# A change to a kernel

A Trainium2 kernel in raw Bass. Each change is traced through the code before it is run; then its result is given, and at the end why.

## The inputs

From the reference program:

~~~python
kernel_name = 'mk_gnn_resnorm_d4_gnn_r16_47c2c6'
~~~

The reference program's inputs, by name, type and shape:

~~~text
x: float32 [12500, 128]
src: int32 [200000]
dst: int32 [200000]
edge_type_8: int32 [200000]
edge_weight: float32 [200000]
L0_gnn_W1: float32 [128, 256]
L0_gnn_W2: float32 [256, 128]
L1_gnn_weight: float32 [4, 128, 128]
L1_gnn_w_comp: float32 [8, 4]
L1_gnn_root_weight: float32 [128, 128]
L1_gnn_bias: float32 [128]
L2_gnn_W: float32 [128, 128]
L2_gnn_b: float32 [128]
L3_gnn_W: float32 [128, 128]
L3_gnn_att_src: float32 [8, 16]
L3_gnn_att_dst: float32 [8, 16]
L3_gnn_bias: float32 [128]
~~~

## The kernel

This version passes the check below. Parts that the changes do not touch are left out, as marked.

~~~python
import numpy as np
from contextlib import ExitStack
import concourse.bass as bass
from concourse import mybir
F32 = mybir.dt.float32
I32 = mybir.dt.int32
BF16 = mybir.dt.bfloat16
ALU = mybir.AluOpType
ACT = mybir.ActivationFunctionType
AX = mybir.AxisListType
P = 128
N = 12500
# ... lines 13 to 96 left out
def gnn_kernel(nc, x, src, dst, edge_type_8, edge_weight, W1, W2, Vb, w_comp, root, bias1,
# ... lines 98 to 100 left out
    with ctx:
        def sb(name, shape, dt=F32):
            return ctx.enter_context(nc.sbuf_tensor(name, shape, dt))
        def sem(name):
            if name not in sems:
                sems[name] = ctx.enter_context(nc.semaphore(name))
            return sems[name]
# ... lines 108 to 113 left out
        body = nc.dram_tensor("body", (NPAD, ROW7), F32, kind="Internal").ap()
# ... lines 115 to 125 left out
        ring = sb("ring", [P, RING, K, ROW5])
# ... lines 127 to 144 left out
        fast = sb("fast", [P, 1])
        slow = sb("slow", [P, 1])
        wround = sb("wround", [P, 1])
        rounds = sb("rounds", [1, 4], I32)
# ... lines 149 to 205 left out
        for name in ("load", "copied", "made", "fin", "dve", "pe", "act", "pool", "issued",
                     "slot", "staged", "g0", "g1", "g2", "g3", "g4", "g5", "g6", "l0", "l1", "l2", "l3", "l4", "l5", "l6", "selected", "added",
# ... lines 208 to 226 left out
        with nc.Block() as block:
# ... lines 228 to 289 left out
            def _(dve):
# ... lines 291 to 341 left out
                c(nc.vector.tensor_scalar(fast[:, :], psum[:, 3, 0:1], 0.0, None, ALU.is_equal))
                c(nc.vector.tensor_scalar(slow[:, :], fast[:, :], -1.0, 1.0, ALU.mult, ALU.add))
# ... lines 344 to 407 left out
        after = [2 * CELLS]
# ... lines 409 to 412 left out
        srcwin, code, rank, whole = (in_state(EC) for _ in range(4))
# ... lines 414 to 454 left out
        def edge_tables(table):
# ... lines 456 to 723 left out
            with nc.Block() as block:
                @block.vector
                def _(dve):
# ... lines 727 to 763 left out
                    c(nc.vector.tensor_scalar(fast[:, :], psum[:, 7, 0:1], 0.0, fast[:, :],
                                              ALU.is_equal, ALU.mult))
                    c(nc.vector.tensor_scalar(slow[:, :], fast[:, :], -1.0, 1.0, ALU.mult, ALU.add))
                    for i, most in ((0, TILES), (1, ONE), (2, CHUNKS), (3, E // ONE)):
                        c(nc.vector.tensor_scalar(rounds[0:1, i:i + 1], slow[0:1, :], float(most - 1), 1.0,
                                                  ALU.mult, ALU.add))
                    c(nc.vector.tensor_scalar(tabW, tabW, fast[:, :], None, ALU.mult))
# ... lines 771 to 819 left out
        def unsorted_sum(table, from_T, to_T, weighted=True, clear_acc=True):
            key = small[:, 2:3]
            start_rounds(clear_acc=clear_acc)
            with nc.Fori(0, nc.values_load(rounds[0:1, 0:1], min_val=1, max_val=TILES)):
                with nc.Block() as block:
                    @block.vector
                    def _(dve):
                        c = Chain(dve, "dve")
                        c(nc.vector.tensor_copy(base_i[:, NG:NG + 1], wround[0:1, :]))
                        c(nc.vector.tensor_scalar(small[:, 1:2], fast[:, :], OFF, wround[:, :],
# ... lines 830 to 832 left out
                with nc.Fori(0, nc.values_load(rounds[0:1, 2:3], min_val=1, max_val=CHUNKS)) as e:
# ... lines 834 to 869 left out
        after[0] = 2 * CELLS
# ... lines 871 to 1060 left out
        def forward_setup():
            rel = dstrel[:, 0:FS * FK]
            with nc.Block() as block:
# ... lines 1064 to 1074 left out
                def _(dve):
# ... lines 1076 to 1090 left out
                    c(nc.vector.tensor_scalar(rel, rel, 1.0, fast[:, :], ALU.add, ALU.mult))
# ... lines 1092 to 1306 left out
        def typed_setup():
            rel = dstrel[:, 0:RE]
            with nc.Block() as block:
# ... lines 1310 to 1318 left out
                def _(dve):
# ... lines 1320 to 1333 left out
                    c(nc.vector.tensor_scalar(rel, rel, 1.0, fast[:, :], ALU.add, ALU.mult))
# ... lines 1335 to 1830 left out
        def project(kind):
            with nc.Block() as block:
# ... lines 1833 to 1938 left out
                def _(dve):
# ... lines 1940 to 2025 left out
                    if kind == "rel":
                        c = Chain(dve, "dve")
                        c(nc.vector.memset(state[:, RW1:(1 + BASES) * RW1], 0.0))
                        c(nc.vector.tensor_scalar(comp[:, :], comp[:, :], fast[:, :], None, ALU.mult))
# ... lines 2030 to 2121 left out
        def row_factor(kind):
            with nc.Block() as block:
                @block.vector
                def _(dve):
                    c = Chain(dve, "dve")
                    n, f, y, z, m = (rown[:, i, :] for i in (0, 1, 2, 3, 4))
                    if kind == "log":
                        c(nc.vector.tensor_scalar(z, n, EPS, None, ALU.add))
                        c(nc.vector.reciprocal(z, z))
                        c(nc.vector.scalar_tensor_tensor(out=n, in0=n, scalar=float(D), in1=z,
                                                         op0=ALU.mult, op1=ALU.mult))
                    c(nc.vector.tensor_scalar(n, n, 1e-30, None, ALU.max))
                    nc.vector.memset(small[:, 8:9], 0.0).then_inc(sem("var"), 1)
                    dve.wait_ge(sem("sdev"), 1)
                    if kind == "log":
                        c(nc.vector.tensor_scalar(y, n, CLIP, None, ALU.min))
                        c(nc.vector.tensor_tensor(z, y, y, ALU.mult))
                        c(nc.vector.tensor_scalar(f, z, 1 / 9, 1 / 7, ALU.mult, ALU.add))
                        for a in (1 / 5, 1 / 3, 1.0):
                            c(nc.vector.tensor_tensor(f, f, z, ALU.mult))
                            c(nc.vector.tensor_scalar(f, f, a, None, ALU.add))
                        c(nc.vector.tensor_scalar(z, y, -1.0, 1.0, ALU.mult, ALU.add))
                        c(nc.vector.reciprocal(z, z))
                        c(nc.vector.tensor_scalar(y, y, 1.0, None, ALU.add))
                        c(nc.vector.tensor_tensor(y, y, z, ALU.mult))
                        nc.vector.memset(small[:, 8:9], 0.0).then_inc(sem("var"), 1)
                        dve.wait_ge(sem("sdev"), 2)
                        c(nc.vector.reciprocal(z, n))
                        c(nc.vector.scalar_tensor_tensor(out=y, in0=y, scalar=0.5, in1=z,
                                                         op0=ALU.mult, op1=ALU.mult))
                        c(nc.vector.tensor_scalar(m, n, 0.1, None, ALU.is_lt))
                        c(nc.vector.tensor_tensor(f, f, m, ALU.mult))
                        c(nc.vector.tensor_scalar(m, m, -1.0, 1.0, ALU.mult, ALU.add))
                        c(nc.vector.tensor_tensor(y, y, m, ALU.mult))
                        c(nc.vector.tensor_tensor(f, f, y, ALU.add))
                    else:
                        c(nc.vector.tensor_scalar(y, n, 15.0, None, ALU.min))
                        c(nc.vector.reciprocal(z, n))
                        nc.vector.memset(small[:, 8:9], 0.0).then_inc(sem("var"), 1)
                        dve.wait_ge(sem("sdev"), 2)
                        c(nc.vector.tensor_tensor(f, y, z, ALU.mult))
                @block.scalar
                def _(act):
                    act.wait_ge(sem("var"), 1)
                    nc.scalar.activation(rown[:, 0, :], rown[:, 0, :], ACT.Sqrt).then_inc(sem("sdev"), 1)
                    act.wait_ge(sem("var"), 2)
                    nc.scalar.activation(rown[:, 2, :], rown[:, 2, :], ACT.Ln if kind == "log" else ACT.Tanh
                                         ).then_inc(sem("sdev"), 1)
            fence()
        att_at = {"acc": 0, "tout": 0}
        def in_att(words, where="tout", parts=P):
            area = acc[:, :] if where == "acc" else tout_flat
            at, att_at[where] = att_at[where], att_at[where] + words
            assert att_at[where] <= area.shape[1], (where, att_at)
            return area[0:parts, at:at + words]
        def by_chunk(ap):
            return ap.rearrange("p (k j) -> p k j", k=K)
        att_rows = [by_chunk(ring_flat[:, w * K * ROW6:(w + 1) * K * ROW6]) for w in range(3)]
        att_rows += [by_chunk(in_att(K * ROW6, "acc")) for _ in range(TURN - 3)]
        sel_of = [sel[:, 0, :, :], sel[:, 1, :, :], Wrel[:, :, :], by_chunk(weights[:, :])]
        sel_of += [by_chunk(in_att(K * WIN, "acc")) for _ in range(TURN - 4)]
        sel_b = [by_chunk(in_att(GE // 2, "acc").bitcast(BF16)) for _ in range(3)]
        sel_edge = [by_chunk(in_att(GE // 2, "acc").bitcast(BF16)) for _ in range(3)]
        node_row = [in_att(ROW7, "acc") for _ in range(TURN)]
        att_idx = in_att(TURN * K, "acc").bitcast(I32).rearrange("p (w k) -> p w k", k=K)
        starts_T = [in_att(P, parts=K * HEADS) for _ in range(TURN)]
        runmax = in_att(P, parts=K * HEADS)
        logits = in_att(K * HEADS)
        runlast = in_att(K * 9).rearrange("p (k c) -> p k c", c=9)
        last_parts = in_att(K * 28 // 2).bitcast(BF16)[:, 0:K * 27].rearrange("p (k s c) -> p k s c", s=3, c=9)
        last_rest = in_att(K * 9).rearrange("p (k c) -> p k c", c=9)
        target_parts = in_att(3 * HEADS).bitcast(BF16).rearrange("p (s c) -> p s c", s=3)
        target_rest = in_att(2 * HEADS)
        cand = in_att(K * HEADS).rearrange("p (k h) -> p k h", h=HEADS)
        absent = in_att(K)
        groupmax = in_att(HEADS)
        elog = in_att(K * HEADS)
        elog2 = in_att(K * HEADS)
        def attention_setup():
            with nc.Block() as block:
                @block.vector
                def _(dve):
                    c = Chain(dve, "dve")
                    c(nc.vector.tensor_scalar(small[:, 1:2], slow[:, :], float(NPAD - P), None, ALU.mult))
                    c(nc.vector.tensor_scalar(small[:, 2:3], fast[:, :], -BIG, None, ALU.mult))
                    c(nc.vector.tensor_scalar(base[:, :], dbase[:, :], fast[:, :], small[:, 1:2],
                                              ALU.mult, ALU.add))
                    c(nc.vector.tensor_copy(base_i[:, 0:NG], base[0:1, :]))
                    c(nc.vector.tensor_tensor(
                        dstrel[:, 0:CHUNKS].rearrange("p (g k) -> p g k", k=K),
                        dstT[:, 0:CHUNKS].rearrange("p (g k) -> p g k", k=K),
                        base[:, :].unsqueeze(2).to_broadcast([P, NG, K]), ALU.subtract))
            fence()
        def edge_by_edge():
            ends = tout_flat[0:1, 0:2].bitcast(I32)
            at = 8
            row_s = tout_flat[0:1, at:at + ROW6]
            at += ROW6
            row_d = tout_flat[0:1, at:at + HEADS]
            at += HEADS
            total = tout_flat[0:1, at:at + ROW7]
            at += ROW7
            logit = tout_flat[0:1, at:at + HEADS]
            at += HEADS
            most = tout_flat[0:1, at:at + HEADS]
            at += HEADS
            below = tout_flat[0:1, at:at + 2 * HEADS]
            at += 2 * HEADS
            factor = tout_flat[0:1, at:at + 2 * HEADS]
            def by_head(ap):
                return ap.rearrange("p (h c) -> p h c", c=CH)
            def spread_heads(ap):
                return ap.unsqueeze(2).to_broadcast([1, HEADS, CH])
            with nc.Fori(0, nc.values_load(rounds[0:1, 3:4], min_val=1, max_val=E // ONE)) as i:
                with nc.Fori(0, nc.values_load(rounds[0:1, 1:2], min_val=1, max_val=ONE)) as j:
                    with nc.Block() as block:
                        @block.sync
                        def _(sp):
                            e = i * ONE + j
                            sp.dma_start(ends[:, 0:1], src[bass.ds(e, 1)].rearrange("(a n) -> a n", a=1)
                                         ).then_inc(sem("load"), 16)
                            sp.dma_start(ends[:, 1:2], dst[bass.ds(e, 1)].rearrange("(a n) -> a n", a=1)
                                         ).then_inc(sem("load"), 16)
                            sp.wait_ge(sem("load"), 32)
                            s = sp.value_load(ends[0:1, 0:1], min_val=0, max_val=N - 1)
                            d = sp.value_load(ends[0:1, 1:2], min_val=0, max_val=N - 1)
                            sp.dma_start(row_s, att_table[bass.ds(s, 1), :]).then_inc(sem("load"), 16)
                            sp.dma_start(row_d, att_table[bass.ds(d, 1), AD:AD + HEADS]
                                         ).then_inc(sem("load"), 16)
                            sp.dma_start(total, body[bass.ds(d, 1), :]).then_inc(sem("load"), 16)
                            sp.wait_ge(sem("added"), 1)
                            sp.dma_start(body[bass.ds(d, 1), :], total).then_inc(sem("load"), 16)
                            sp.wait_ge(sem("load"), 96)
                        @block.scalar
                        def _(act):
                            act.wait_ge(sem("below"), 1)
                            nc.scalar.activation(factor, below, ACT.Exp).then_inc(sem("fac"), 1)
                        @block.vector
                        def _(dve):
                            c = Chain(dve, "dve")
                            dve.wait_ge(sem("load"), 80)
                            c(nc.vector.tensor_tensor(logit, row_s[:, DEN:DEN + HEADS], row_d, ALU.add))
                            c(nc.vector.scalar_tensor_tensor(out=logit, in0=logit, scalar=NEG, in1=logit,
                                                             op0=ALU.mult, op1=ALU.max))
                            c(nc.vector.tensor_scalar(logit, logit, slow[0:1, :], small[0:1, 2:3],
                                                      ALU.mult, ALU.add))
                            c(nc.vector.tensor_tensor(most, total[:, ME:ROW7], logit, ALU.max))
                            nc.vector.tensor_tensor(below[:, 0:HEADS], total[:, ME:ROW7], most, ALU.subtract)
                            nc.vector.tensor_tensor(below[:, HEADS:2 * HEADS], logit, most, ALU.subtract
                                                    ).then_inc(sem("below"), 1)
                            dve.wait_ge(sem("fac"), 1)
                            gain = factor[:, HEADS:2 * HEADS]
                            c(nc.vector.tensor_scalar(gain, gain, slow[0:1, :], None, ALU.mult))
                            for old, new, by in ((by_head(total[:, 0:D]), by_head(row_s[:, 0:D]), spread_heads),
                                                 (total[:, DEN:DEN + HEADS], None, None)):
                                f, g = (by(factor[:, 0:HEADS]), by(gain)) if by else (factor[:, 0:HEADS], gain)
                                if new is not None:
                                    c(nc.vector.tensor_tensor(new, new, g, ALU.mult))
                                c(nc.vector.tensor_tensor(old, old, f, ALU.mult))
                                c(nc.vector.tensor_tensor(old, old, g if new is None else new, ALU.add))
                            nc.vector.tensor_copy(total[:, ME:ROW7], most).then_inc(sem("added"), 1)
                    fence()
        def attention_pass():
            sT = psum[0:K * HEADS, 0, 0:P]
            rB = psum[:, 1, 0:K * HEADS]
            nM = psum[:, 2, 0:K * 9].rearrange("p (k c) -> p k c", c=9)
# ... lines 2288 to 2563 left out
                            pe.wait_ge(sem("selTc"), n + 1)
                            pe.wait_ge(sem("logit"), n)
                            for k in range(K):
                                for p in range(3):
                                    last = nc.tensor.matmul(aE[:, k, :], sel_edge[PAIR[w]][:, k, :],
                                                            target_parts[:, p, :],
                                                            start=(p == 0), stop=(p == 2))
                            last.then_inc(sem("atedge"), 1)
                    def maxima_to_nodes(i):
                        n, w, _ = ahead(i, 2)
                        if there(n):
                            pe.wait_ge(sem("runlast"), n + 1)
                            pe.wait_ge(sem("targets"), n)
                            for k in range(K):
                                for p in range(3):
                                    last = nc.tensor.matmul(nM[:, k, :], sel_b[PAIR[w]][:, k, :],
                                                            last_parts[:, k, p, :],
                                                            start=(p == 0), stop=(p == 2))
                            last.then_inc(sem("nodemax"), 1)
                    def group_sums(i):
                        n, w, _ = ahead(i, 0)
                        if there(n):
                            pe.wait_ge(sem("msg"), n + 1)
                            pe.wait_ge(sem("rowcopy"), n)
                            for k in range(K):
                                last = nc.tensor.matmul(oW, sel_of[w][:, k, :], att_rows[w][:, k, 0:ROW5],
                                                        start=(k == 0), stop=(k == K - 1))
                            last.then_inc(sem("slot"), 1)
                    def step(i):
                        turn_logits(i)
                        turn_maxima(i)
                        turn_selection(i)
                        values_to_edges(i)
                        maxima_to_nodes(i)
                        group_sums(i)
                    every_group(pe, step, -3)
            fence()
        def shared_nodes():
            spot = [0]
            def part(words, parts=HG):
                at, spot[0] = spot[0], spot[0] + words
                assert spot[0] <= NPAD
                return acc[0:parts, at:at + words]
            own = [part(ROW7) for _ in range(2)]
            here = [part(ROW7) for _ in range(2)]
            node_f = [part(1) for _ in range(2)]
            node_i = [part(1).bitcast(I32) for _ in range(2)]
            picked = [part(HG) for _ in range(2)]
            same = [part(NG) for _ in range(2)]
            other = [part(NG) for _ in range(2)]
            maxT = part(NG, HEADS)
            apart = part(HEADS * NG, HEADS).rearrange("p (h n) -> p h n", n=NG)
            wide = part(HEADS * NG).rearrange("p (h n) -> p h n", n=NG)
            most = [part(HEADS) for _ in range(2)]
            below = [part(2 * HEADS) for _ in range(2)]
            factor = [part(2 * HEADS) for _ in range(2)]
            QH = 2
            spreadP = [psum[0:HG, 2 + q, 0:QH * NG].rearrange("p (h n) -> p h n", n=NG)
                       for q in range(HEADS // QH)]
            sumP = [psum[0:HG, 6 + h, 0:ROW5] for h in range(2)]
            def by_head(ap):
                return ap.rearrange("p (h c) -> p h c", c=CH)
            def spread_heads(ap):
                return ap.unsqueeze(2).to_broadcast([HG, HEADS, CH])
            with nc.Block() as block:
                @block.sync
                def _(sp):
                    for h in range(2):
                        sp.dma_start(own[h], firsts[h * HG:(h + 1) * HG, :]).then_inc(sem("load"), 16)
                    sp.wait_ge(sem("load"), 32)
                @block.gpsimd
                def _(pool):
                    for h in range(2):
                        pool.wait_ge(sem("staged"), h + 1)
                        pool.indirect_dma_start(
                            out=here[h], out_offset=None, in_=body,
                            in_offset=bass.IndirectOffsetOnAxis(ap=node_i[h], axis=0)).then_inc(sem("g0"), 16)
                    pool.wait_ge(sem("g0"), 32)
                    pool.wait_ge(sem("added"), 1)
                    for h in range(2):
                        pool.indirect_dma_start(
                            out=body, out_offset=bass.IndirectOffsetOnAxis(ap=node_i[h], axis=0),
                            in_=here[h], in_offset=None).then_inc(sem("g1"), 16)
                    pool.wait_ge(sem("g1"), 32)
                    pool.dma_reset(range(sem("g0").num, sem("g1").num + 1))
                @block.tensor
                def _(pe):
                    pe.wait_ge(sem("load"), 32)
                    for h in range(2):
                        last = nc.tensor.transpose(psum[0:HEADS, 0, h * HG:(h + 1) * HG],
                                                   own[h][:, ME:ROW7], ident[0:HG, 0:HG])
                    last.then_inc(sem("vT"), 1)
                    pe.wait_ge(sem("made"), 1)
                    for q in range(HEADS // QH):
                        last = nc.tensor.matmul(psum[0:HG, 2 + q, 0:QH * NG], ones[0:HEADS, 0:HG],
                                                apart[:, q * QH:(q + 1) * QH, :].rearrange("p h n -> p (h n)"),
                                                start=True, stop=True)
                    last.then_inc(sem("atedge"), 1)
                    pe.wait_ge(sem("msg"), 1)
                    for h in range(2):
                        for g in range(2):
                            last = nc.tensor.matmul(sumP[h], same[g][:, h * HG:(h + 1) * HG], own[g][:, 0:ROW5],
                                                    start=(g == 0), stop=(g == 1))
                    last.then_inc(sem("summed"), 1)
                @block.scalar
                def _(act):
                    act.wait_ge(sem("below"), 1)
                    for h in range(2):
                        last = nc.scalar.activation(factor[h], below[h], ACT.Exp)
                    last.then_inc(sem("fac"), 1)
                @block.vector
                def _(dve):
                    c = Chain(dve, "dve")
                    for h in range(2):
                        c(nc.vector.tensor_tensor(picked[h], base[0:HG, h * HG:(h + 1) * HG], ident[0:HG, 0:HG],
                                                  ALU.mult))
                        c(nc.vector.tensor_reduce(node_f[h], picked[h], axis=AX.X, op=ALU.add))
                        nc.vector.tensor_copy(node_i[h], node_f[h]).then_inc(sem("staged"), 1)
                    for h in range(2):
                        c(nc.vector.tensor_scalar(same[h], base[0:HG, :], node_f[h], None, ALU.is_equal))
                        c(nc.vector.tensor_scalar(other[h], same[h], 1.0, BIG, ALU.subtract, ALU.mult))
                    dve.wait_ge(sem("vT"), 1)
                    c(nc.vector.tensor_copy(maxT, psum[0:HEADS, 0, 0:NG]))
                    nc.vector.tensor_tensor(
                        apart, maxT.unsqueeze(1).to_broadcast([HEADS, HEADS, NG]),
                        ident[0:HEADS, 0:HEADS].unsqueeze(2).to_broadcast([HEADS, HEADS, NG]), ALU.mult
                    ).then_inc(sem("made"), 1)
                    dve.wait_ge(sem("atedge"), 1)
                    dve.wait_ge(sem("g0"), 32)
                    for h in range(2):
                        for q in range(HEADS // QH):
                            ins = nc.vector.tensor_tensor(
                                wide[:, q * QH:(q + 1) * QH, :], spreadP[q],
                                other[h].unsqueeze(1).to_broadcast([HG, QH, NG]), ALU.add)
                        c(ins)
                        c(nc.vector.tensor_reduce(most[h], wide, axis=AX.X, op=ALU.max))
                        c(nc.vector.tensor_tensor(most[h], most[h], here[h][:, ME:ROW7], ALU.max))
                        nc.vector.tensor_tensor(below[h][:, 0:HEADS], own[h][:, ME:ROW7], most[h], ALU.subtract)
                        ins = nc.vector.tensor_tensor(below[h][:, HEADS:2 * HEADS], here[h][:, ME:ROW7], most[h],
                                                      ALU.subtract)
                        if h == 0:
                            c(ins)
                    ins.then_inc(sem("below"), 1)
                    dve.wait_ge(sem("fac"), 1)
                    for h in range(2):
                        for x, f in ((own[h], factor[h][:, 0:HEADS]), (here[h], factor[h][:, HEADS:2 * HEADS])):
                            nc.vector.tensor_tensor(by_head(x[:, 0:D]), by_head(x[:, 0:D]), spread_heads(f),
                                                    ALU.mult)
                            ins = nc.vector.tensor_tensor(x[:, DEN:DEN + HEADS], x[:, DEN:DEN + HEADS], f,
                                                          ALU.mult)
                    ins.then_inc(sem("msg"), 1)
                    dve.wait_ge(sem("msg"), 1)
                    dve.wait_ge(sem("summed"), 1)
                    for h in range(2):
                        ins = nc.vector.tensor_tensor(here[h][:, 0:ROW5], here[h][:, 0:ROW5], sumP[h], ALU.add)
                    ins.then_inc(sem("added"), 1)
            fence()
        def attention():
            attention_setup()
            edge_by_edge()
            attention_pass()
            shared_nodes()
        edge_tables(rows0)
        for table in (rows0, gcn_table):
            unsorted_sum(table, dstT, srcT)
            cell_pass(table)
            if table is rows0:
# ... lines 2731 to 2765 left out
    return run(nc, [arrays], core_ids=[0]).results[0]["out"]
~~~

## The check

Each version is built for the chip and then run in the instruction-level simulator with its race detector on. The run must end, and the outputs must be finite and agree with the reference within bounds. A version can fail by a data race, a semaphore race, a deadlock, NaN or inf, wrong values, a read of memory that it has not written, or a refusal by the build. The simulator fills memory that was never written with NaN and refuses most reads of bytes that still belong to an earlier tile. The race detector takes semaphore waits and drains, with what follows from them, as order. Queue order serves between TensorE's matmuls and transposes, except in the row-tile case below; on another engine it does not order a compute instruction's write after an earlier compute instruction's read, whatever the distance. It also counts as data races, when nothing orders them, two engines on one PSUM bank and 32-partition quadrant, reads included; two matmuls from different row tiles of one tiling mode into one bank and quadrant; and two Pool instructions in which different Q7 cores both read or both write the same 16 partitions, the cores being counted from each operand's start partition. A wait on an engine's compute instruction covers its earlier compute instructions. Most reads of SBUF or PSUM bytes last written under another tensor's name are refused, padding included.

## Change 1, to the kernel above

~~~diff
--- before.py
+++ after.py
@@ -2644,7 +2644,7 @@
                         pool.indirect_dma_start(
                             out=body, out_offset=bass.IndirectOffsetOnAxis(ap=node_i[h], axis=0),
                             in_=here[h], in_offset=None).then_inc(sem("g1"), 16)
-                    pool.wait_ge(sem("g1"), 32)
+                        pool.wait_ge(sem("g1"), h * 16 + 16)
                     pool.dma_reset(range(sem("g0").num, sem("g1").num + 1))
                 @block.tensor
                 def _(pe):
~~~

### Trace

1. The diff has one hunk, in the `@block.gpsimd` body of `shared_nodes`. It removes `pool.wait_ge(sem("g1"), 32)`, which stood after the scatter loop. It adds `pool.wait_ge(sem("g1"), h * 16 + 16)` inside the loop, after each `indirect_dma_start` into `body`. The places touched are semaphore g1, the DRAM tensor `body`, the SBUF areas `here[0..1]` and `node_i[0..1]`, and the later `dma_reset`. No shape, bank or index changes.

2. Run the Pool stream by hand. In the gather loop, h=0 waits staged >= 1 and issues the gather of `here[0]`; h=1 waits staged >= 2 and issues the gather of `here[1]`. Then `pool.wait_ge(sem("g0"), 32)` and `pool.wait_ge(sem("added"), 1)` follow. In the scatter loop, h=0 issues scatter 0 (g1 rises by 16) and waits g1 >= 16. Then h=1 issues scatter 1 (g1 rises to 32) and waits g1 >= 32. There is no middle trip, since `range(2)` has two.

3. Can the wait at 16 be met by the wrong increments? The Trainium skill's DMA page warns that two DMAs in flight sharing one semaphore can fill each other's count. At the first wait only scatter 0 has been issued, because the Pool queue has not reached scatter 1. All 16 increments must therefore be scatter 0's own. At the second wait the value 32 is the total of both, so it cannot be reached before both have landed. The old form had both in flight but waited only for the total; the new one is never in the ambiguous case.

4. Does a stale count on g1 matter? The printed block names g1 only in these scatters, the waits and the reset, and the next block comes after `fence()`. The old wait for 32 needed a start at 0 to cover both scatters, and so do the new ones. The code of `fence` is left out. The new total equals the old total, so what the reset or fence finds at the end is the same: g0 = 32, g1 = 32.

5. Does the removed wait leave something uncovered? It guarded `pool.dma_reset(range(sem("g0").num, sem("g1").num + 1))` and the block's end. The last trip has h=1, and 1 * 16 + 16 = 32, the same wait on the same queue directly before the reset. Both DMAs are complete there, and g0 was already waited to 32 before the loop.

6. Could the earlier stop cause a deadlock? Scatter 0 needs `node_i[0]`, written by `nc.vector.tensor_copy(node_i[h], node_f[h]).then_inc(sem("staged"), 1)`, and `here[0]`, final at added = 1. It waits for no other engine. No engine in the block waits for g1: Vector waits on vT, made's neighbours atedge and g0, then fac, msg and summed; PE on load, made and msg; Activation on below; SP on load. The wait at 16 therefore depends only on a DMA already issued, and on GpSimd's path all 16 engines post their increment, whatever the shape.

7. Is `here[1]` ready when scatter 1 starts later? The increment of added hangs on the last of the two `tensor_tensor` additions, h=1, and a wait on an engine's compute instruction covers its earlier compute instructions. Nothing in Vector's stream after that writes `here` or `node_i`, so the later start exposes no read.

8. What of the two scatters over `body`? They may name the same row when one node is shared between groups of the two halves. Formerly both were in flight and the total wait followed; now scatter 0 has landed before scatter 1 is issued. Do their data agree on a shared row? `same[g]` compares against `base`, all NG groups, and sumP sums over g=0 and g=1, so both halves form the same sum over the same gathered row. The last writer gives equivalent values either way, with order now fixed. Writes of `body` after the block are behind `fence()`.

9. Is the new wait legal and well formed? h is a Python integer in an unrolled loop, so the operands are the constants 16 and 32, both multiples of 16. No instruction with memory operands is added, and space is unchanged.

10. Weighing: no fault was found. The riskiest new point is the wait at 16 between the scatters; it is closed by the fact that only the h=0 `.then_inc(sem("g1"), 16)` precedes it. The line before the reset still reaches 32. The change only adds order and costs one DMA latency. The version is expected to pass.

Verdict before the run: it passes the check (chance of passing: 97 in 100).

### Result

The version passed the check. It also gave the right result on a Trainium2 chip.

## Why change 1 passed

A near version failed with a data race:

~~~text
RaceCondition: Single-core race (core 0)
WRITE(body) without proper synchronization with prior op WRITE(body) that updates g1 to 16, but this WRITE only waited on g1 >= 0 since its last clear or decrement (19712 increments before that are not counted). Both are SDMA packets (numbered per (queue, engine) ring, over the whole run, in the order their producers registered them): prior is packets on SWDGE queue 0 (qPoolDynamic) engines 0,1,2,3,4,5,6,7,8,9,12,13,14,15 (#5438 on engine 0); current is packets on SWDGE queue 0 (qPoolDynamic) engines 0,1,2,3,4,5,6,7,10,11,12,13,14,15 (#5439 on engine 0): the two DMAs spray these bytes over the [cut]
[cut]
~~~

From that version to this one:

~~~diff
--- before.py
+++ after.py
@@ -2203,7 +2203,4 @@
                 def _(dve):
                     c = Chain(dve, "dve")
-                    c(nc.vector.memset(slow[:, :], 1.0))
-                    c(nc.vector.memset(fast[:, :], 0.0))
-                    c(nc.vector.memset(rounds[0:1, 1:2], 60))
                     c(nc.vector.tensor_scalar(small[:, 1:2], slow[:, :], float(NPAD - P), None, ALU.mult))
                     c(nc.vector.tensor_scalar(small[:, 2:3], fast[:, :], -BIG, None, ALU.mult))
@@ -2648,5 +2645,5 @@
                             out=body, out_offset=bass.IndirectOffsetOnAxis(ap=node_i[h], axis=0),
                             in_=here[h], in_offset=None).then_inc(sem("g1"), 16)
-                    pool.wait_ge(sem("g1"), 32)
+                        pool.wait_ge(sem("g1"), h * 16 + 16)
                     pool.dma_reset(range(sem("g0").num, sem("g1").num + 1))
                 @block.tensor
~~~

The easiest place to break is the pair of scatters into `body`: both rows come from `node_i`, and two groups may name one node. `pool.wait_ge(sem("g1"), h * 16 + 16)` now stands inside the loop. At h=0 only scatter 0 has been issued, so g1 >= 16 means all of its increments; scatter 1 starts afterwards. At h=1 the wait is 32, as before, ahead of `dma_reset`.

The near version had only the wait for 32 after both. Its message shows this: the prior WRITE(body) "updates g1 to 16", while the current one "only waited on g1 >= 0". It also forced `slow` to 1 and `fast` to 0, so `base` became `dbase * 0 + (NPAD - P)`: every group in both halves named the same row, and the scatters overlapped.

The original kernel has the same late wait. There the values of `fast` and `dbase` likely kept the two halves on different rows; if so, the inputs protected it, not an order. The rule is the skill's: DMAs are not ordered by sharing a queue or engine; only the full completion count is order. The message applies it to these writes. The new wait combined with the forced memsets was not run.

The trace in hindsight. The forecast was right. Step 3 decided it, with step 8 naming the risk: formerly both scatters in flight over possibly equal rows, "with order now fixed". Step 8 weighed equal values but did not say that the overlap itself is a data race whatever the values; the near version's message shows that it is. Step 6 says "No engine in the block waits for g1"; Pool does, at 16 and at 32, though no other engine does, so its conclusion stands. Step 4 rested partly on the left-out `fence`; the pass settles that g1 starts clean for the checker, and the message speaks of a "last clear or decrement". The original passed with its late wait, so on the drawn inputs its two halves likely named no common row.

To carry over. When two indirect scatters on one queue write the same DRAM tensor, check whether their index sets can overlap for any input, and look for a wait on the first one's full count before the second is issued; a joint wait after both orders neither against the other.
